# A change to a kernel

A Trainium2 kernel in raw Bass. Each change is traced through the code before it is run; then its result is given, and at the end why.

## The inputs

From the reference program:

~~~python
kernel_name = 'mk_gnn_preln_d1_gnn_r8_c5ca94'
~~~

The reference program's inputs, by name, type and shape:

~~~text
x: float32 [6250, 128]
src: int32 [206250]
dst: int32 [206250]
edge_attr_128: float32 [206250, 128]
L0_gnn_eps: float32 [1]
L0_gnn_W1: float32 [128, 256]
L0_gnn_b1: float32 [256]
L0_gnn_gamma1: float32 [256]
L0_gnn_beta1: float32 [256]
L0_gnn_W2: float32 [256, 128]
L0_gnn_b2: float32 [128]
L0_gnn_gamma2: float32 [128]
L0_gnn_beta2: float32 [128]
~~~

## The kernel

This version passes the check below.

~~~python
import concourse.bass as bass
from concourse import mybir
from contextlib import ExitStack
F32 = mybir.dt.float32
I32 = mybir.dt.int32
ALU = mybir.AluOpType
ACT = mybir.ActivationFunctionType
AX = mybir.AxisListType
def gnn_layer(nc, x, src, dst, edge, eps, W1, b1, gamma1, beta1, W2, b2, gamma2, beta2, out, h_rows):
    P = 128
    N, D = x.shape
    E = src.shape[0]
    F = W1.shape[1]
    FC = F // P
    NBLK = -(-N // P)
    NREST = N - (NBLK - 1) * P
    K = 16
    GE = K * P
    NG = E // GE
    TAIL = E - NG * GE
    TT = -(-TAIL // P)
    TREST = TAIL - (TT - 1) * P
    NT = NG * K + TT
    NCH = -(-NT // P)
    NTP = NCH * P
    NGP = NTP // K
    FULLT = E // P
    CROW = FULLT - (NCH - 1) * P
    W = 80
    NB = 4
    NACC = NBLK * P + P
    PAD = 1.0e6
    Q = 512
    NQ = -(-N // Q)
    LN_EPS = 1e-5
    ctx = ExitStack()
    with ctx:
        def sb(name, shape, dt=F32):
            return ctx.enter_context(nc.sbuf_tensor(name, shape, dt))
        def sem(name):
            return ctx.enter_context(nc.semaphore(name))
        xs = sb("xs", [P, NBLK, D])
        hT = sb("hT", [P, NBLK * P])
        acc = sb("acc", [P, 2, NACC])
        stage = sb("stage", [P, 2 * NB * K * D])
        ebuf = stage[:, 0:NB * K * D].rearrange("p (b k d) -> p b k d", b=NB, k=K)
        gbuf = stage[:, NB * K * D:].rearrange("p (b k d) -> p b k d", b=NB, k=K)
        y1 = stage[:, 0:FC * NQ * Q].rearrange("p (c n) -> p c n", c=FC)
        y2 = acc[:, 1, :]
        hs = stage[:, 0:NBLK * D].rearrange("p (i d) -> p i d", i=NBLK)
        raw_i = stage[:, 8192:8192 + 2 * NCH * P].bitcast(I32).rearrange("p (a c e) -> p a c e", a=2, c=NCH)
        raw_f = stage[:, 12288:12288 + 2 * NCH * P].rearrange("p (a c e) -> p a c e", a=2, c=NCH)
        idxT = sb("idxT", [P, 2, NTP])
        rel = sb("rel", [P, NTP])
        base_f = sb("base_f", [P, NGP])
        base_i = sb("base_i", [P, NGP], I32)
        idx_ring = sb("idx_ring", [P, NB, K], I32)
        onehot = sb("onehot", [P, 2, K, P])
        chk = onehot[:, :, :, :].rearrange("p a k w -> p (a k w)")
        iota = sb("iota", [P, P])
        ident = sb("ident", [P, P])
        ones = sb("ones", [P, P])
        row0 = sb("row0", [P, P])
        stats = sb("stats", [P, NBLK, 6])
        mv = sb("mv", [P, NBLK, 2])
        rstd = sb("rstd", [P, NBLK])
        nmr = sb("nmr", [P, NBLK])
        eps_c = sb("eps_c", [P, 1])
        viol = sb("viol", [P, 2])
        flag = sb("flag", [P, 1], I32)
        w1s = sb("w1s", [P, F])
        w2s = sb("w2s", [P, FC, D])
        prm = sb("prm", [P, 9])
        epsb = sb("epsb", [P, 1])
        bstat = sb("bstat", [P, FC, NQ, 6])
        bmv = sb("bmv", [P, FC, 2])
        bsc = sb("bsc", [P, FC, 3])
        otile = acc[:, 0, 0:NBLK * P].rearrange("p (i d) -> p i d", d=D)
        wbase = sb("wbase", [P, NBLK])
        bank = [ctx.enter_context(nc.psum_tensor(f"bank{i}", [P, Q], F32)) for i in range(8)]
        ps_sum = [bank[0], bank[1]]
        ps_deg = [bank[2], bank[3]]
        x_in, idx_in, prm_in = sem("x_in"), sem("idx_in"), sem("prm_in")
        const_ok = sem("const_ok")
        c_fill = sem("c_fill")
        pads = sem("pads")
        dve = sem("dve_step")
        act = sem("act_step")
        pe = sem("pe_step")
        h_out = sem("h_out")
        setup_done = sem("setup_done")
        slot_free = sem("slot_free")
        e_landed = [sem(f"e_landed{i}") for i in range(NB)]
        g_landed = [sem(f"g_landed{i}") for i in range(NB)]
        idx_ready = sem("idx_ready")
        oh_ready = sem("oh_ready")
        ps_free = sem("ps_free")
        passed = [sem(f"passed{i}") for i in range(3)]
        sl = {n: sem("slow_" + n) for n in ("loaded", "gathered", "idx", "onehot", "mm", "added")}
        mlp_mm, mlp_ev, mlp_dve, mlp_norm, mlp_out, o_ready = (sem(n) for n in (
            "mlp_mm", "mlp_ev", "mlp_dve", "mlp_norm", "mlp_out", "o_ready"))
        tp_ready = sem("tp_ready")
        y_norm = sem("y_norm")
        act_sq = sem("act_sq")
        chain = sem("chain")
        tail_zeroed = sem("tail_zeroed")
        z_ready = sem("z_ready")
        tail_done = sem("tail_done")
        sl["step"] = sem("slow_step")
        sl["added2"] = sem("slow_added_tail")
        block = ctx.enter_context(nc.Block())
        edge_g = edge[0:NG * GE, :].rearrange("(g k p) d -> g p k d", k=K, p=P)
        TPB = Q // P
        HB = [list(range(i, min(i + TPB, NBLK))) for i in range(0, NBLK, TPB)]
        IB = [(a, list(range(i, min(i + TPB, NCH)))) for a in range(2) for i in range(0, NCH, TPB)]
        def edge_load(sp, b, g, landed):
            for h in range(2):
                ks = slice(h * K // 2, (h + 1) * K // 2)
                sp.dma_start(ebuf[:, b, ks, :], edge_g[bass.ds(g, 1), :, ks, :].rearrange("g p k d -> (g p) k d")).then_inc(landed, 16)
        def tail_load(sp, landed):
            sp.dma_start(ebuf[:, 0, 0:TT - 1, :], edge[NG * GE:NG * GE + (TT - 1) * P, :].rearrange("(k p) d -> p k d", p=P)).then_inc(landed, 16)
            sp.dma_start(ebuf[0:TREST, 0, TT - 1, :], edge[NG * GE + (TT - 1) * P:E, :]).then_inc(landed, 16)
        @block.sync
        def _(sp):
            sp.wait_ge(pads, 2)
            for a, v in enumerate((src, dst)):
                full = (NCH - 1) * P * P
                sp.dma_start(raw_i[:, a, 0:NCH - 1, :], v[0:full].rearrange("(c p e) -> p c e", p=P, e=P)).then_inc(idx_in, 16)
                sp.dma_start(raw_i[0:CROW, a, NCH - 1, :], v[full:full + CROW * P].rearrange("(p e) -> p e", e=P)).then_inc(idx_in, 16)
                sp.dma_start(raw_i[CROW:CROW + 1, a, NCH - 1, 0:TREST], v[FULLT * P:E].rearrange("(p e) -> p e", p=1)).then_inc(idx_in, 16)
            sp.dma_start(xs[:, 0:NBLK - 1, :], x[0:(NBLK - 1) * P, :].rearrange("(i p) d -> p i d", p=P)).then_inc(x_in, 16)
            sp.dma_start(xs[0:NREST, NBLK - 1, :], x[(NBLK - 1) * P:N, :]).then_inc(x_in, 16)
            sp.dma_start(w1s[:, :], W1).then_inc(prm_in, 16)
            sp.dma_start(w2s[:, :, :], W2.rearrange("(c p) d -> p c d", p=P)).then_inc(prm_in, 16)
            with nc.allow_non_contiguous_dma(reason="short parameter vectors"):
                for j, v in enumerate((b1, gamma1, beta1)):
                    sp.dma_start(prm[:, FC * j:FC * j + FC], v.rearrange("(c p) -> p c", p=P)).then_inc(prm_in, 16)
                for j, v in enumerate((b2, gamma2, beta2)):
                    sp.dma_start(prm[:, 3 * FC + j:3 * FC + j + 1], v.rearrange("(p c) -> p c", c=1)).then_inc(prm_in, 16)
                sp.dma_start(epsb[:, :], eps.rearrange("(p c) -> p c", c=1).to_broadcast([P, 1])).then_inc(prm_in, 16)
            sp.wait_ge(act, 1)
            sp.dma_start(h_rows[0:(NBLK - 1) * P, :].rearrange("(i p) d -> p i d", p=P), hs[:, 0:NBLK - 1, :]).then_inc(h_out, 16)
            sp.dma_start(h_rows[(NBLK - 1) * P:N, :], hs[0:NREST, NBLK - 1, :]).then_inc(h_out, 16)
            sp.wait_ge(h_out, 32)
            sp.wait_ge(setup_done, 2)
            slow = sp.value_load(flag[0:1, 0:1], min_val=0, max_val=E)
            with sp.If(slow < 1):
                with sp.Fori(0, NG // NB) as it:
                    for b in range(NB):
                        sp.wait_ge(slot_free, it * NB + b + 1)
                        sp.sem_inc(passed[0], 1)
                        edge_load(sp, b, it * NB + b, e_landed[b])
                sp.wait_ge(tail_zeroed, 1)
                tail_load(sp, e_landed[0])
            with sp.Else():
                with sp.Fori(0, NG) as g:
                    sp.wait_ge(sl["added"], g * (NBLK) + 1)
                    sp.sem_inc(passed[0], 1)
                    edge_load(sp, 0, g, sl["loaded"])
                sp.wait_ge(sl["added"], NG * NBLK + 2)
                tail_load(sp, sl["loaded"])
            for i in range(len(HB)):
                sp.wait_ge(o_ready, i + 1)
                lo, n = HB[i][0], len(HB[i])
                if HB[i][-1] == NBLK - 1:
                    n -= 1
                    sp.dma_start(out[(NBLK - 1) * P:N, :], otile[0:NREST, NBLK - 1, :]).then_inc(mlp_out, 16)
                if n:
                    sp.dma_start(out[lo * P:(lo + n) * P, :].rearrange("(i p) d -> p i d", p=P), otile[:, lo:lo + n, :]).then_inc(mlp_out, 16)
            sp.wait_ge(mlp_out, 16 * (len(HB) + (1 if len(HB[-1]) > 1 else 0)))
        def gathers(gp, b, tiles, landed):
            for k in range(tiles):
                gp.indirect_dma_start(gbuf[:, b, k, :], None, h_rows[:, :],
                                      bass.IndirectOffsetOnAxis(ap=idx_ring[:, b, k:k + 1], axis=0)).then_inc(landed, 16)
        @block.gpsimd
        def _(gp):
            nc.gpsimd.iota(iota[:, :], [[1, P]], base=0, channel_multiplier=0, allow_small_or_imprecise_dtypes=True).then_inc(const_ok, 1)
            nc.gpsimd.iota(wbase[:, :], [[P, NBLK]], base=0, channel_multiplier=0, allow_small_or_imprecise_dtypes=True).then_inc(const_ok, 1)
            nc.gpsimd.memset(ones[:, :], 1.0).then_inc(c_fill, 1)
            gp.wait_ge(c_fill, 1)
            nc.gpsimd.affine_select(out=ident[:, :], in_=ones[:, :], compare_op=ALU.is_equal, fill=0.0, base=0,
                                    pattern=[[-1, P]], channel_multiplier=1).then_inc(const_ok, 1)
            nc.gpsimd.affine_select(out=row0[:, :], in_=ones[:, :], compare_op=ALU.is_equal, fill=0.0, base=0,
                                    pattern=[[0, P]], channel_multiplier=1).then_inc(const_ok, 1)
            gp.wait_ge(h_out, 32)
            gp.wait_ge(setup_done, 2)
            slow = gp.value_load(flag[0:1, 0:1], min_val=0, max_val=E)
            with gp.If(slow < 1):
                with gp.Fori(0, NG // NB) as it:
                    for b in range(NB):
                        gp.wait_ge(idx_ready, it * NB + b + 1)
                        gp.sem_inc(passed[1], 1)
                        gathers(gp, b, K, g_landed[b])
                gp.wait_ge(idx_ready, NG + 1)
                gathers(gp, 0, TT, g_landed[0])
            with gp.Else():
                with gp.Fori(0, NG) as g:
                    gp.wait_ge(sl["idx"], g + 1)
                    gp.sem_inc(passed[1], 1)
                    gathers(gp, 0, K, sl["gathered"])
                gp.wait_ge(sl["idx"], NG + 1)
                gathers(gp, 0, TT, sl["gathered"])
        @block.scalar
        def _(ac):
            ac.wait_ge(dve, 1)
            nc.scalar.activation(rstd[:, :], mv[:, :, 1], ACT.Sqrt, bias=eps_c[:, :], scale=1.0).then_inc(act_sq, 1)
            ac.wait_ge(dve, 2)
            for i in range(NBLK):
                last = nc.scalar.activation(hs[:, i, :], xs[:, i, :], ACT.Relu, bias=nmr[:, i:i + 1], scale=rstd[:, i:i + 1])
            last.then_inc(act, 1)
            ac.wait_ge(mlp_dve, 1)
            nc.scalar.activation(bsc[:, :, 2], bmv[:, :, 1], ACT.Sqrt, bias=eps_c[:, :], scale=1.0).then_inc(act_sq, 1)
            ac.wait_ge(mlp_dve, 2)
            for q in range(NQ):
                for c in range(FC):
                    n = min(Q, N - q * Q)
                    nc.scalar.activation(y1[:, c, q * Q:q * Q + n], y1[:, c, q * Q:q * Q + n], ACT.Relu,
                                         bias=bsc[:, c, 1:2], scale=bsc[:, c, 0:1]).then_inc(y_norm, 1)
            ac.wait_ge(mlp_dve, 3)
            nc.scalar.activation(bsc[:, 0:1, 2], bmv[:, 0:1, 1], ACT.Sqrt, bias=eps_c[:, :], scale=1.0).then_inc(act_sq, 1)
            ac.wait_ge(mlp_dve, 4)
            for q in range(NQ):
                n = min(Q, N - q * Q)
                nc.scalar.activation(y2[:, q * Q:q * Q + n], y2[:, q * Q:q * Q + n], ACT.Relu,
                                     bias=bsc[:, 0, 1:2], scale=bsc[:, 0, 0:1]).then_inc(y_norm, 1)
        @block.vector
        def _(ve):
            n_chain = [0]
            def link(ins):
                n_chain[0] += 1
                ins.then_inc(chain, 1)
                ve.wait_ge(chain, n_chain[0])
            nc.vector.memset(xs[:, NBLK - 1, :], 0.0).then_inc(pads, 1)
            nc.vector.memset(raw_i[:, 0, NCH - 1, :], 0)
            nc.vector.memset(raw_i[:, 1, NCH - 1, :], int(PAD)).then_inc(pads, 1)
            nc.vector.memset(eps_c[:, :], LN_EPS)
            nc.vector.memset(acc[:, :, :], 0.0)
            ve.wait_ge(x_in, 32)
            for i in range(NBLK):
                last = nc.vector.bn_stats(stats[:, i, :], xs[:, i, :])
            link(last)
            for i in range(NBLK):
                last = nc.vector.bn_aggr(mv[:, i, :], stats[:, i, :])
            last.then_inc(dve, 1)
            ve.wait_ge(act_sq, 1)
            link(nc.vector.reciprocal(rstd[:, :], rstd[:, :]))
            nc.vector.scalar_tensor_tensor(out=nmr[:, :], in0=mv[:, :, 0], scalar=-1.0, in1=rstd[:, :],
                                           op0=ALU.mult, op1=ALU.mult).then_inc(dve, 1)
            ve.wait_ge(idx_in, 96)
            nc.vector.tensor_copy(raw_f[:, :, :, :], raw_i[:, :, :, :]).then_inc(dve, 1)
            n = 0
            for a, cs in IB:
                n += 1
                ve.wait_ge(pe, n)
                w = len(cs) * P
                last = nc.vector.tensor_copy(idxT[:, a, cs[0] * P:cs[0] * P + w], bank[4 + n % 4][:, 0:w])
                last.then_inc(dve, 1)
            ve.wait_ge(pe, n + 1)
            nc.vector.tensor_copy(base_i[:, :], bank[0][:, 0:NGP])
            link(nc.vector.tensor_copy(base_f[:, :], bank[0][:, 0:NGP]))
            link(nc.vector.tensor_tensor(rel[:, :].rearrange("p (g k) -> p g k", k=K), idxT[:, 1, :].rearrange("p (g k) -> p g k", k=K),
                                         base_f[:, :].unsqueeze(2).to_broadcast([P, NGP, K]), ALU.subtract))
            link(nc.vector.tensor_scalar(chk[:, 0:NT], rel[:, 0:NT], float(W), None, ALU.is_ge))
            link(nc.vector.scalar_tensor_tensor(out=chk[:, 0:NT], in0=rel[:, 0:NT], scalar=PAD / 2, in1=chk[:, 0:NT],
                                                op0=ALU.is_lt, op1=ALU.mult))
            link(nc.vector.scalar_tensor_tensor(out=chk[:, 0:NT], in0=rel[:, 0:NT], scalar=0.0, in1=chk[:, 0:NT],
                                                op0=ALU.is_lt, op1=ALU.add))
            nc.vector.tensor_reduce(viol[:, 0:1], chk[:, 0:NT], axis=AX.X, op=ALU.add).then_inc(dve, 1)
            ve.wait_ge(pe, n + 2)
            nc.vector.tensor_copy(flag[:, :], bank[1][:, 0:1])
            m = n + 2
            for i, blks in enumerate(HB):
                m += 1
                ve.wait_ge(pe, m)
                w = len(blks) * P
                last = nc.vector.tensor_copy(hT[:, blks[0] * P:blks[0] * P + w], bank[4 + m % 4][:, 0:w])
                last.then_inc(dve, 1)
            nc.vector.memset(viol[:, 1:2], 0.0).then_inc(setup_done, 2)
            def build(slot, oh, col, tiles, width, r):
                return nc.vector.tensor_tensor(
                    onehot[:, oh, 0:tiles, 0:width], iota[:, 0:width].unsqueeze(1).to_broadcast([P, tiles, width]),
                    r.unsqueeze(2).to_broadcast([P, tiles, width]), ALU.is_equal)
            def evac(g_base, oh, width):
                nc.vector.tensor_tensor(acc[:, 0, bass.ds(g_base, width)], acc[:, 0, bass.ds(g_base, width)],
                                        ps_sum[oh][:, 0:width], ALU.add)
                return nc.vector.tensor_tensor(acc[:, 1, bass.ds(g_base, width)], acc[:, 1, bass.ds(g_base, width)],
                                               ps_deg[oh][:, 0:width], ALU.add)
            ve.wait_ge(setup_done, 2)
            ve.wait_ge(const_ok, 4)
            slow = ve.value_load(flag[0:1, 0:1], min_val=0, max_val=E)
            with ve.If(slow < 1):
                ve.sem_inc(slot_free, NB)
                ve.sem_inc(ps_free, 2)
                with ve.Fori(0, NG // NB) as it:
                    for b in range(NB):
                        g = it * NB + b
                        ve.wait_ge(slot_free, g + 1)
                        nc.vector.tensor_copy(idx_ring[:, b, :], idxT[:, 0, bass.ds(g * K, K)]).then_inc(idx_ready, 1)
                        ve.wait_ge(ps_free, g + 1)
                        build(b, b % 2, None, K, W, rel[:, bass.ds(g * K, K)]).then_inc(oh_ready, 1)
                        ve.wait_ge(slot_free, g + NB + 1)
                        base = ve.value_load(base_i[0:1, bass.ds(g, 1)], min_val=0, max_val=N - 1)
                        evac(base, b % 2, W).then_inc(ps_free, 1)
                ve.wait_ge(slot_free, NG + 1)
                nc.vector.memset(ebuf[:, 0, TT - 1, :], 0.0).then_inc(tail_zeroed, 1)
                nc.vector.tensor_copy(idx_ring[:, 0, 0:TT], idxT[:, 0, NG * K:NT]).then_inc(idx_ready, 1)
                build(0, 0, None, TT, W, rel[:, NG * K:NT]).then_inc(oh_ready, 1)
                ve.wait_ge(slot_free, NG + NB + 1)
                base = ve.value_load(base_i[0:1, NG:NG + 1], min_val=0, max_val=N - 1)
                link_fast = evac(base, 0, W)
                link_fast.then_inc(tail_done, 1)
            with ve.Else():
                ve.sem_inc(sl["added"], 1)
                def windows(g, tiles, dests):
                    with ve.Fori(0, NBLK) as w:
                        nc.vector.tensor_copy(rel[:, 0:tiles], dests).then_inc(sl["step"], 1)
                        ve.wait_ge(sl["step"], (g * NBLK + w) * 2 + 1)
                        nc.vector.tensor_tensor(rel[:, 0:tiles], rel[:, 0:tiles],
                                                wbase[:, bass.ds(w, 1)].to_broadcast([P, tiles]), ALU.subtract).then_inc(sl["step"], 1)
                        ve.wait_ge(sl["step"], (g * NBLK + w) * 2 + 2)
                        build(0, 0, None, tiles, P, rel[:, 0:tiles]).then_inc(sl["onehot"], 1)
                        ve.wait_ge(sl["mm"], g * NBLK + w + 1)
                        evac(w * P, 0, P).then_inc(sl["added"], 1)
                        ve.wait_ge(sl["added"], g * NBLK + w + 2)
                with ve.Fori(0, NG) as g:
                    nc.vector.tensor_copy(idx_ring[:, 0, :], idxT[:, 0, bass.ds(g * K, K)]).then_inc(sl["idx"], 1)
                    windows(g, K, idxT[:, 1, bass.ds(g * K, K)])
                nc.vector.memset(ebuf[:, 0, TT - 1, :], 0.0).then_inc(sl["added"], 1)
                ve.wait_ge(sl["added"], NG * NBLK + 2)
                nc.vector.tensor_copy(idx_ring[:, 0, 0:TT], idxT[:, 0, NG * K:NT]).then_inc(sl["idx"], 1)
                with ve.Fori(0, NBLK) as w:
                    nc.vector.tensor_tensor(rel[:, 0:TT], idxT[:, 1, NG * K:NT],
                                            wbase[:, bass.ds(w, 1)].to_broadcast([P, TT]), ALU.subtract).then_inc(sl["step"], 1)
                    ve.wait_ge(sl["step"], w + (NG * NBLK * 2 + 1))
                    build(0, 0, None, TT, P, rel[:, 0:TT]).then_inc(sl["onehot"], 1)
                    ve.wait_ge(sl["mm"], w + (NG * NBLK + 1))
                    evac(w * P, 0, P).then_inc(sl["added2"], 1)
                    ve.wait_ge(sl["added2"], w + 1)
                ve.sem_inc(tail_done, 1)
            ve.wait_ge(tail_done, 1)
            ve.wait_ge(prm_in, 144)
            link(nc.vector.tensor_scalar(acc[:, 1, 0:N], acc[:, 1, 0:N], 1.0, None, ALU.max))
            link(nc.vector.reciprocal(acc[:, 1, 0:N], acc[:, 1, 0:N]))
            link(nc.vector.tensor_tensor(acc[:, 0, 0:N], acc[:, 0, 0:N], acc[:, 1, 0:N], ALU.mult))
            link(nc.vector.tensor_scalar(epsb[:, :], epsb[:, :], 1.0, None, ALU.add))
            nc.vector.scalar_tensor_tensor(out=acc[:, 0, 0:N], in0=hT[:, 0:N], scalar=epsb[:, :], in1=acc[:, 0, 0:N],
                                           op0=ALU.mult, op1=ALU.add).then_inc(z_ready, 1)
            def scale_shift(c, nch, pg, pb, after, sq):
                link(last_stat[0])
                for cc in range(nch):
                    last_stat[0] = nc.vector.bn_aggr(bmv[:, cc, :], bstat[:, cc, :, :].rearrange("p q s -> p (q s)"))
                last_stat[0].then_inc(mlp_dve, 1)
                ve.wait_ge(act_sq, sq)
                link(nc.vector.reciprocal(bsc[:, 0:nch, 2], bsc[:, 0:nch, 2]))
                link(nc.vector.tensor_tensor(bsc[:, 0:nch, 0], prm[:, pg:pg + nch], bsc[:, 0:nch, 2], ALU.mult))
                link(nc.vector.tensor_tensor(bsc[:, 0:nch, 1], bmv[:, 0:nch, 0], bsc[:, 0:nch, 0], ALU.mult))
                nc.vector.tensor_tensor(bsc[:, 0:nch, 1], prm[:, pb:pb + nch], bsc[:, 0:nch, 1], ALU.subtract).then_inc(mlp_dve, 1)
            last_stat = [None]
            t = 0
            for q in range(NQ):
                for c in range(FC):
                    n = min(Q, N - q * Q)
                    ve.wait_ge(mlp_mm, t + 1)
                    link(nc.vector.tensor_scalar(y1[:, c, q * Q:q * Q + n], bank[t % 8][:, 0:n], prm[:, c:c + 1], None, ALU.add))
                    last_stat[0] = nc.vector.bn_stats(bstat[:, c, q, :], y1[:, c, q * Q:q * Q + n])
                    if t < NQ * FC - 1:
                        last_stat[0].then_inc(mlp_ev, 1)
                    t += 1
            scale_shift(0, FC, FC, 2 * FC, None, 2)
            for q in range(NQ):
                n = min(Q, N - q * Q)
                ve.wait_ge(mlp_mm, t + 1)
                link(nc.vector.tensor_scalar(y2[:, q * Q:q * Q + n], bank[t % 8][:, 0:n], prm[:, 3 * FC:3 * FC + 1], None, ALU.add))
                last_stat[0] = nc.vector.bn_stats(bstat[:, 0, q, :], y2[:, q * Q:q * Q + n])
                if q < NQ - 1:
                    last_stat[0].then_inc(mlp_ev, 1)
                t += 1
            scale_shift(0, 1, 3 * FC + 1, 3 * FC + 2, None, 3)
            for i, blks in enumerate(HB):
                ve.wait_ge(tp_ready, i + 1)
                w = len(blks) * P
                lo = blks[0]
                nc.vector.tensor_tensor(otile[:, lo:lo + len(blks), :], xs[:, lo:lo + len(blks), :],
                                        bank[i % 8][:, 0:w].rearrange("p (i d) -> p i d", d=D), ALU.add).then_inc(o_ready, 1)
        @block.tensor
        def _(te):
            te.wait_ge(const_ok, 4)
            te.wait_ge(dve, 3)
            n = 0
            for a, cs in IB:
                n += 1
                if n > 4:
                    te.wait_ge(dve, 3 + n - 4)
                for j, c in enumerate(cs):
                    last = nc.tensor.transpose(bank[4 + n % 4][:, j * P:(j + 1) * P], raw_f[:, a, c, :], ident[:, :])
                last.then_inc(pe, 1)
            te.wait_ge(dve, 3 + n)
            nc.tensor.matmul(bank[0][:, 0:NGP], row0[:, :], idxT[:, 1, :].rearrange("p (g k) -> p g k", k=K)[:, :, 0],
                             start=True, stop=True).then_inc(pe, 1)
            te.wait_ge(dve, 3 + n + 1)
            nc.tensor.matmul(bank[1][:, 0:1], ones[:, :], viol[:, 0:1], start=True, stop=True).then_inc(pe, 1)
            m = n + 2
            te.wait_ge(act, 1)
            for i, blks in enumerate(HB):
                m += 1
                if i >= 4:
                    te.wait_ge(dve, 3 + n + 1 + i - 3)
                for j, c in enumerate(blks):
                    last = nc.tensor.transpose(bank[4 + m % 4][:, j * P:(j + 1) * P], hs[:, c, :], ident[:, :])
                last.then_inc(pe, 1)
            def group(b, oh, tiles, width):
                for k in range(tiles):
                    o = onehot[:, oh, k, 0:width]
                    nc.tensor.matmul(ps_sum[oh][:, 0:width], ebuf[:, b, k, :], o, start=(k == 0), stop=False)
                    nc.tensor.matmul(ps_sum[oh][:, 0:width], gbuf[:, b, k, :], o, start=False, stop=(k == tiles - 1))
                    last = nc.tensor.matmul(ps_deg[oh][:, 0:width], ones[:, :], o, start=(k == 0), stop=(k == tiles - 1))
                return last
            te.wait_ge(setup_done, 2)
            slow = te.value_load(flag[0:1, 0:1], min_val=0, max_val=E)
            with te.If(slow < 1):
                with te.Fori(0, NG // NB) as it:
                    for b in range(NB):
                        te.wait_ge(e_landed[b], it * 32 + 32)
                        te.wait_ge(g_landed[b], it * (16 * K) + 16 * K)
                        te.wait_ge(oh_ready, it * NB + b + 1)
                        group(b, b % 2, K, W).then_inc(slot_free, 1)
                te.wait_ge(e_landed[0], (NG // NB) * 32 + 32)
                te.wait_ge(g_landed[0], (NG // NB) * 16 * K + 16 * TT)
                te.wait_ge(oh_ready, NG + 1)
                group(0, 0, TT, W).then_inc(slot_free, 1)
            with te.Else():
                with te.Fori(0, NG) as g:
                    te.wait_ge(sl["loaded"], g * 32 + 32)
                    te.wait_ge(sl["gathered"], g * (16 * K) + 16 * K)
                    te.sem_inc(passed[2], 1)
                    with te.Fori(0, NBLK) as w:
                        te.wait_ge(sl["onehot"], g * NBLK + w + 1)
                        group(0, 0, K, P).then_inc(sl["mm"], 1)
                te.wait_ge(sl["loaded"], NG * 32 + 32)
                te.wait_ge(sl["gathered"], NG * 16 * K + 16 * TT)
                with te.Fori(0, NBLK) as w:
                    te.wait_ge(sl["onehot"], w + (NG * NBLK + 1))
                    group(0, 0, TT, P).then_inc(sl["mm"], 1)
            te.wait_ge(z_ready, 1)
            t = 0
            for q in range(NQ):
                for c in range(FC):
                    n = min(Q, N - q * Q)
                    if t >= 8:
                        te.wait_ge(mlp_ev, t - 7)
                    nc.tensor.matmul(bank[t % 8][:, 0:n], w1s[:, c * P:(c + 1) * P], acc[:, 0, q * Q:q * Q + n],
                                     start=True, stop=True).then_inc(mlp_mm, 1)
                    t += 1
            for q in range(NQ):
                n = min(Q, N - q * Q)
                te.wait_ge(y_norm, (q + 1) * FC)
                if q >= 8:
                    te.wait_ge(mlp_ev, NQ * FC - 1 + q - 7)
                for c in range(FC):
                    last = nc.tensor.matmul(bank[t % 8][:, 0:n], w2s[:, c, :], y1[:, c, q * Q:q * Q + n],
                                            start=(c == 0), stop=(c == FC - 1))
                last.then_inc(mlp_mm, 1)
                t += 1
            for i, blks in enumerate(HB):
                te.wait_ge(y_norm, NQ * FC + i + 1)
                if i >= 8:
                    te.wait_ge(o_ready, i - 7)
                for j, c in enumerate(blks):
                    w = min(P, N - c * P)
                    last = nc.tensor.transpose(bank[i % 8][0:w, j * P:(j + 1) * P], y2[:, c * P:c * P + w], ident[:, :])
                last.then_inc(tp_ready, 1)
_INS = ['x', 'src', 'dst', 'edge_attr_128', 'L0_gnn_eps', 'L0_gnn_W1', 'L0_gnn_b1', 'L0_gnn_gamma1', 'L0_gnn_beta1',
        'L0_gnn_W2', 'L0_gnn_b2', 'L0_gnn_gamma2', 'L0_gnn_beta2']
def kernel(**inputs):
    import numpy as _np
    import concourse.bacc as _bacc
    from concourse import mybir as _mybir
    from concourse.bass_utils import run_bass_kernel_spmd as _run
    nc = _bacc.Bacc("TRN2", target_bir_lowering=False, num_devices=1)
    arrays, args = {}, []
    for name in _INS:
        a = _np.ascontiguousarray(inputs[name])
        arrays[f"in_{name}"] = a
        args.append(nc.dram_tensor(f"in_{name}", a.shape, _mybir.dt.from_np(a.dtype), kind="ExternalInput").ap())
    shape = inputs['x'].shape
    args.append(nc.dram_tensor("out_x", shape, _mybir.dt.float32, kind="ExternalOutput").ap())
    args.append(nc.dram_tensor("h_rows", shape, _mybir.dt.float32, kind="Internal").ap())
    gnn_layer(nc, *args)
    r = _run(nc, [arrays], core_ids=[0])
    return r.results[0]["out_x"]
~~~

## The check

Each version is built for the chip and then run in the instruction-level simulator with its race detector on. The run must end, and the outputs must be finite and agree with the reference within bounds. A version can fail by a data race, a semaphore race, a deadlock, NaN or inf, wrong values, a read of memory that it has not written, or a refusal by the build. The simulator fills memory that was never written with NaN and refuses most reads of bytes that still belong to an earlier tile.

## Change 1, to the kernel above

~~~diff
--- before.py
+++ after.py
@@ -291,20 +291,20 @@
             with ve.If(slow < 1):
                 ve.sem_inc(slot_free, NB)
                 ve.sem_inc(ps_free, 2)
+                for g in range(2):
+                    nc.vector.tensor_copy(idx_ring[:, g, :], idxT[:, 0, g * K:(g + 1) * K]).then_inc(idx_ready, 1)
+                build(0, 0, None, K, W, rel[:, 0:K]).then_inc(oh_ready, 1)
                 with ve.Fori(0, NG // NB) as it:
                     for b in range(NB):
                         g = it * NB + b
-                        ve.wait_ge(slot_free, g + 1)
-                        nc.vector.tensor_copy(idx_ring[:, b, :], idxT[:, 0, bass.ds(g * K, K)]).then_inc(idx_ready, 1)
-                        ve.wait_ge(ps_free, g + 1)
-                        build(b, b % 2, None, K, W, rel[:, bass.ds(g * K, K)]).then_inc(oh_ready, 1)
-                        ve.wait_ge(slot_free, g + NB + 1)
+                        ve.wait_ge(slot_free, g + 3)
+                        nc.vector.tensor_copy(idx_ring[:, (b + 2) % NB, :],
+                                              idxT[:, 0, bass.ds((g + 2) * K, K)]).then_inc(idx_ready, 1)
+                        build(b, (b + 1) % 2, None, K, W, rel[:, bass.ds((g + 1) * K, K)]).then_inc(oh_ready, 1)
+                        ve.wait_ge(slot_free, g + (NB + 1))
                         base = ve.value_load(base_i[0:1, bass.ds(g, 1)], min_val=0, max_val=N - 1)
                         evac(base, b % 2, W).then_inc(ps_free, 1)
-                ve.wait_ge(slot_free, NG + 1)
                 nc.vector.memset(ebuf[:, 0, TT - 1, :], 0.0).then_inc(tail_zeroed, 1)
-                nc.vector.tensor_copy(idx_ring[:, 0, 0:TT], idxT[:, 0, NG * K:NT]).then_inc(idx_ready, 1)
-                build(0, 0, None, TT, W, rel[:, NG * K:NT]).then_inc(oh_ready, 1)
                 ve.wait_ge(slot_free, NG + NB + 1)
                 base = ve.value_load(base_i[0:1, NG:NG + 1], min_val=0, max_val=N - 1)
                 link_fast = evac(base, 0, W)
@@ -423,10 +423,12 @@
                         te.wait_ge(e_landed[b], it * 32 + 32)
                         te.wait_ge(g_landed[b], it * (16 * K) + 16 * K)
                         te.wait_ge(oh_ready, it * NB + b + 1)
+                        te.wait_ge(ps_free, it * NB + b + 1)
                         group(b, b % 2, K, W).then_inc(slot_free, 1)
                 te.wait_ge(e_landed[0], (NG // NB) * 32 + 32)
                 te.wait_ge(g_landed[0], (NG // NB) * 16 * K + 16 * TT)
                 te.wait_ge(oh_ready, NG + 1)
+                te.wait_ge(ps_free, NG + 1)
                 group(0, 0, TT, W).then_inc(slot_free, 1)
             with te.Else():
                 with te.Fori(0, NG) as g:
~~~

### Trace

1. Hunks in order.
 - Prologue, Vector fast branch: adds copies of index groups 0 and 1 to `idx_ring` slots 0 and 1 (`idx_ready` +2), and `build(0, 0, ...)` of `onehot` buffer 0 (`oh_ready` +1).
 - Loop: `wait_ge(slot_free, g + 3)`; the index copy is for group g+2 into slot `(b + 2) % NB`; the build is for group g+1 into buffer `(b + 1) % 2`; the Vector wait on `ps_free` is gone; `evac` of group g into `acc` stays last.
 - Epilogue: `wait_ge(slot_free, NG + 1)`, the tail index copy and the tail build are removed.
 - Tensor queue: `wait_ge(ps_free, it * NB + b + 1)` before each group, and `wait_ge(ps_free, NG + 1)` before the tail group. Banks 0 to 3 are touched.

2. Does `idx_ring` get overwritten early? `slot_free` starts at NB=4 and rises once per group on PE. At trip g the wait for g+3 means g-1 groups are done, so 0..g-2. Group g+2 uses the slot of group g-2. PE waited for that group's gathers through `g_landed`, so its slot is free. At g=0 the value 4 covers 3, and slot 2 is unused. At g=2, 5 means group 0 is done and slot 0 is free. The index ring is ordered.

3. Do `gbuf` and `ebuf` stay safe? Group g gathers after `idx_ready` reaches g+1. Groups 0 and 1 come from the prologue. For g=6, the copy runs at trip 4 after `slot_free` >= 7, so groups 0..2 are done; slot 2 was group 2's. The SP wait of g+1 is unchanged. Both hold.

4. Are the last trip's indices in bounds? At g=NG-1 the copy reads columns (NG+1)*K to (NG+2)*K, so NG+2 <= NGP is needed. The loop covers NG//NB times 4 groups and the waits assume NG is a multiple of 4. With one tail group, NG+1 is 1 or 5 modulo 8, and NGP is a multiple of 8, so NGP >= NG+4. These columns were written: `idxT` is filled over all NTP columns and padded source rows are 0. The extra copy goes to slot 1, last used by group NG-3, which is done at `slot_free` >= NG+2. No gather reads it. The tail build makes K tiles from `rel`, which is written to NTP; PE reads only TT. This closes.

5. Counts. `idx_ready` ends at 2+NG; GpSimd asks for NG+1. `oh_ready` ends at 1+NG; PE asks for NG+1. `ps_free` is 2 at the start and g+2 before evac g, NG+2 at the end; PE asks for g+1, then NG+1. Group 0 asks 1, group 2 asks 3, given by evac 0. Evac 0 needs `slot_free` 5, given by group 0. There is no cycle.

6. Is `onehot` overwritten under PE? Trip g builds group g+1 into the buffer of group g-1. Trip g-1 ended its wait at `slot_free` >= g+4, so groups 0..g-1 are done. For g=1, group 2 enters buffer 0 after 5, group 0 done. It is ordered although the g+3 wait alone would not do it.

7. Are the PSUM banks safe? Group g writes banks g%2 and 2+g%2. Its `ps_free` wait of g+1 covers evac g-2, the last reader of them. Evac g waits for `slot_free` g+5, that is group g complete. Evac g-1 may read the other pair while group g writes; these are different banks. No collision.

8. Is the accumulation in `acc` ordered between neighbouring groups? Each evac reads `acc[:, 0, bass.ds(g_base, width)]` and writes it back, then the same for row 1. In the old loop, build g stood after evac g-1 on the Vector queue. Its `oh_ready` gated PE group g, whose `slot_free` gated evac g. So a semaphore path ran from evac g-1 through build g and PE to evac g.

9. In the new loop, build g is issued in trip g-1 before evac g-1. PE group g needs `oh_ready` g+1, met by that build, and `ps_free` g+1, met by evac g-2. Neither waits for evac g-1. Take g=1: group 1 needs `oh_ready` 2 (trip 0, before evac 0) and `ps_free` 2 (the initial `sem_inc`). It can finish before evac 0. Trip 1's wait `slot_free` >= 6 then says nothing about evac 0, and evac 1 reads `acc` with evac 0's write unordered. At g=5, group 5 needs `ps_free` 6, from evac 3; evac 4 is uncovered. The tail's `ps_free` NG+1 comes from evac NG-2, so that wait does not cover evac NG-1.

10. Could another wait close it? Trip g's index copy feeds gathers of group g+2, and its build g+1 feeds group g+1; both lead to PE work later than group g. The `slot_free` g+3 wait is already met. `value_load` reads `base_i`, not `acc`, and waits on no semaphore of evac g-1. No Vector wait on `ps_free` remains.

11. Do the windows overlap, and does Vector order suffice? Width is 80. The fast branch requires each group's relative destinations below 80, and destinations that advance with the groups put the next base usually inside the previous window. The Trainium skill's Vector engine page says the DRAIN does not make a same-engine read-after-write safe and that a semaphore is needed by the compiler's view. It also reports that one intervening Vector operation removed the stale read on silicon, and here an index copy and a build intervene. That measurement is no semaphore edge for a race detector. The printed kernel orders dependent Vector operations by `link` and, in the slow branch, by waiting on `added` (at the tail `added2`) after each evac.

12. Remaining place: the memset of `ebuf` slot 0. The removed `slot_free` NG+1 wait is covered by the last trip's NG+4, and group NG-4 is long done. SP loads only after `tail_zeroed`. Closed.

13. Weighing: ring, bank, count and bound checks close. The read-modify-write of overlapping `acc` windows loses its semaphore path, on every pair of adjacent groups in the loop, from trip 1 onward. The forecast is a data race in SBUF on `acc`; the residual doubt is whether in-order Vector execution with two operations between is accepted.

Verdict before the run: it fails with a data race (chance of passing: 12 in 100).

### Result

The version failed with a data race.

~~~text
RaceCondition: Single-core race (core 0)
READ(acc) without proper synchronization with prior op WRITE(acc) which is DVE instruction #142, but this READ is only synchronized with DVE instructions through #141.
Prior Instruction I-914 : DVE TensorTensor out=[dt.float32@acc_set:R[DVE_tmp_917][[12800, 128], [1, 80]]] in=[dt.float32@acc_set:R[DVE_tmp_917][[12800, 128], [1, 80]], dt.float32@bank0_set:[[512, 128], [1, 80]]] op=AluOpType.add 
Current Instruction I-955 : DVE TensorTensor out=[dt.float32@acc_set:R[DVE_tmp_958][[12800, 128], [1, 80]]] in=[dt.float32@acc_set:R[DVE_tmp_958][[12800, 128], [1, 80]], dt.float32@bank1_set:[[512, 128], [1, 80]]] op=AluOpType.add 
~~~

## Trying a fix

Step 9 found this: I-914 is the row-0 add of evac 0 (bank0), DVE #142; I-955 is evac 1's (bank1), ordered only through #141. The patch makes each evac wait for its predecessor's `ps_free` count: g + 2 in the loop, NG + 2 at the tail.

~~~diff
--- before.py
+++ after.py
@@ -303,8 +303,10 @@
                         build(b, (b + 1) % 2, None, K, W, rel[:, bass.ds((g + 1) * K, K)]).then_inc(oh_ready, 1)
                         ve.wait_ge(slot_free, g + (NB + 1))
+                        ve.wait_ge(ps_free, g + 2)
                         base = ve.value_load(base_i[0:1, bass.ds(g, 1)], min_val=0, max_val=N - 1)
                         evac(base, b % 2, W).then_inc(ps_free, 1)
                 nc.vector.memset(ebuf[:, 0, TT - 1, :], 0.0).then_inc(tail_zeroed, 1)
                 ve.wait_ge(slot_free, NG + NB + 1)
+                ve.wait_ge(ps_free, NG + 2)
                 base = ve.value_load(base_i[0:1, NG:NG + 1], min_val=0, max_val=N - 1)
                 link_fast = evac(base, 0, W)
~~~

Two from the initial `sem_inc` plus g evacs make g + 2, so evac g follows the increment on evac g-1's last add. Trip 0 finds 2, and the tail finds NG + 2, so no wait starves. Builds and index copies stay ahead of evac. The remaining risk is a second race in the early builds or ring copies, which the first one hid; the waits on `slot_free` appear to cover those. Chance of passing: 90 in 100.

The patched version passed the check.

The run confirms that both waits together satisfy the checker and that no second fault was hidden; the patched version was not run on a chip. The patch adds the semaphore edge between neighbouring evacs that the checker asks for, and the early copies and builds stay; by the code and the pages the result on a chip did not depend on that edge. Raising Tensor's two `ps_free` waits by one would also order the adds, but would hold each group behind the previous evac. Neither wait was tested alone.

## Why change 1 failed

The rule comes from the message: a read of `acc` needs a synchronisation that covers the previous write, even though both are on the Vector queue. Before the change, `oh_ready` from a build placed after the previous evac, then `slot_free`, carried that order.

On a chip the result is probably unharmed (not run). The Trainium skill's Vector engine page measured that one intervening Vector operation removes the stale read, though with other patterns; here three stand between same-row adds in the loop and two at the tail.

On a chip. Only the checker objects to this; by the code and the pages no harm to the result on a chip follows (not run).

The trace in hindsight. The forecast was right, by the real cause. Step 9 decided it, and recounting confirms its g=5 value too.

The result settles the doubt left in steps 11 and 13: the checker does not accept queue order with operations between. The patched version passes with ring, banks, bounds and the removed waits unchanged, which agrees with steps 2 to 7 and 12.

To carry over. When a producer step is moved ahead of an accumulate in a software pipeline, check whether the semaphore chain through the other engine still carries the previous accumulate's completion to the next read of the same accumulator.
